# A change to a kernel

A Trainium2 kernel in raw Bass. Each change is traced through the code before it is run; then its result is given, and at the end why.

## The inputs

The reference program's inputs, by name, type and shape:

~~~text
x: float32 [8, 512, 256]
cond_256: float32 [8, 64]
L0_cond_q_right: float32 [4, 64]
L0_cond_spectral_gate: float32 [1, 1, 1, 64]
L0_ffn_W_in: float32 [256, 256]
L0_ffn_b_in: float32 [256]
L0_ffn_W_gate: float32 [256, 8]
L0_ffn_b_gate: float32 [8]
L0_ffn_W1: float32 [8, 256, 1024]
L0_ffn_b1: float32 [8, 1024]
L0_ffn_W2: float32 [8, 1024, 256]
L0_ffn_b2: float32 [8, 256]
L0_ffn_W_out: float32 [256, 256]
L0_ffn_b_out: float32 [256]
~~~

## The kernel

This version passes the check below. Parts that the changes do not touch are left out, as marked.

~~~python
import concourse.bass as bass
from concourse import mybir
from contextlib import ExitStack
def moe_program(nc, x, cond, q_right, gate, W_in, b_in, W_gate, b_gate, W1, b1, W2, b2, W_out, b_out, out):
    f32, f16, bf16, i32 = mybir.dt.float32, mybir.dt.float16, mybir.dt.bfloat16, mybir.dt.int32
    ALU, ACT, AX = mybir.AluOpType, mybir.ActivationFunctionType, mybir.AxisListType
    P = 128
    N, D = x.shape
    E, _, F = W1.shape
    KD, KF = D // P, F // P
    NT = N // P
    K = 2
    TS = 256
    H = TS // P
    NTILE = (K * N + E * (TS - 1)) // TS
    NA = NTILE * H
    CH = D // 4
    NCOND = cond.shape[0]
    XG = 4
    NG = NT // XG
    NP = NT // 2
# ... lines 22 to 28 stand in the diff
        def sb(name, shape, dt):
            return ctx.enter_context(nc.sbuf_tensor(name, shape, dt))
        def sem(name):
            return ctx.enter_context(nc.semaphore(name))
        bank = [ctx.enter_context(nc.psum_tensor(f"bank{i}", [P, 512], f32)) for i in range(8)]
        FB = [bank[i] for i in (0, 1, 6, 7)]
        XB = [bank[i] for i in (2, 3)]
        YB = [bank[i] for i in (4, 5)]
        LB = [bank[i] for i in (6, 7)]
        TB = [bank[i] for i in (2, 3)]
        ZB = [bank[i] for i in (0, 1, 4, 5)]
        w1s = sb("w1s", [P, E, 2, KD, F], f16)
        w2s = sb("w2s", [P, E, 2, KF, D], f16)
        ident = sb("ident", [P, P], f32)
        ones = sb("ones", [P, P], f32)
        ones16 = sb("ones16", [P, P], f16)
        ones3 = sb("ones3", [3, P], bf16)
        before = sb("before", [P, P], f16)
# ... lines 47 to 68 left out
        bT = sb("bT", [P, E * KF + KD], f32)
# ... lines 70 to 72 left out
        def cut1(at, n, pattern, **sizes):
            return front1[:, at:at + n].rearrange(pattern, **sizes)
# ... lines 75 to 81 stand in the diff
        b3f = front1[0:3, 12544:12544 + 3 * D].rearrange("p (q d) -> p q d", q=3)
        b3r = front1[0:3, 13312:13312 + 3 * D // 2].bitcast(bf16).rearrange("p (q d) -> p q d", q=3)
        bin3 = front1[0:3, 13696:13696 + D].bitcast(bf16)
        xt_sb = cut2(0, NT * D, "p (i t k c) -> p i t k c", t=2, k=KD, c=P)
        xt_t = cut2(0, NT * D, "p (t k c) -> p t k c", k=KD, c=P)
# ... lines 87 to 94 left out
        mx = sb("mx", [P, 6, NT], f32)
        route = sb("route", [P, K, NT], f32)
        cnt = sb("cnt", [P, 8, E], f32)
        cnti = sb("cnti", [P, 2, E], i32)
        order_i = sb("order_i", [P, E], i32)
# ... lines 100 to 103 left out
        sloti = sb("sloti", [P, 3, K, NT], i32)
        slot16 = sb("slot16", [P, 2, K, NT], f16)
        ptmp = sb("ptmp", [P, NA], f32)
        dmap = sb("dmap", [P, NA], f32)
        dst = sb("dst", [P, NA], i32)
        src = sb("src", [P, 2, NA], i32)
# ... lines 110 to 126 stand in the diff
        h12 = sb("h12", [P, E, 2], f32)
        kk = sb("kk", [P, 6, E], f32)
# ... lines 129 to 143 stand in the diff
        raw2 = region[:, RR + RAW:RR + 2 * RAW].rearrange("p (k d) -> p k d", k=KF)
        ohb = region[:, 0:K * P * NT // 2].bitcast(f16).rearrange("p (k b c q) -> p k b c q", k=K, c=P, q=2)
        oha = region[:, 4096:4096 + K * NA * NT].bitcast(f16).rearrange("p (k b s c q) -> p k b s c q", k=K, s=2, c=NA,
                                                                        q=2)
        CT = 2
# ... lines 149 to 159 left out
        s_x = [sem(f"x_loaded{i}") for i in range(NG)]
# ... lines 161 to 173 left out
        s_we = sem("weff_copied")
        s_wgp = sem("gate_product")
        s_wg = sem("gate_copied")
# ... lines 177 to 179 left out
        s_zpr, s_zc, s_zsq = sem("z_product"), sem("z_copied"), sem("z_squared")
# ... lines 181 to 185 left out
        s_ord = sem("expert_order_ready")
# ... lines 187 to 193 left out
        s_zm = sem("z_norm_max_product")
        s_sq1, s_sq2 = sem("w1_squared"), sem("w2_squared")
# ... lines 196 to 206 stand in the diff
        s_yp, s_ys = sem("y_product"), sem("y_ready")
        s_sc = [sem(f"rows_scattered{i}") for i in range(2)]
# ... lines 209 to 221 left out
        z_t = zbuf.rearrange("(t p) d -> p t d", p=P)
# ... lines 223 to 229 left out
        def later(i, n):
            return not isinstance(i, int) or i >= n
        GT = NT * P * K // TS // E
# ... lines 233 to 247 left out
        def _(sp):
            for half in range(2):
                rows = slice(half * CH, (half + 1) * CH)
                with nc.allow_non_contiguous_dma(reason="a few hundred words, one per channel"):
                    sp.dma_start(qsrc[rows, 0:4], q_right.rearrange("c q -> q c")).then_inc(s_q, 16)
                    sp.dma_start(qsrc[rows, 4:4 + NCOND], cond.rearrange("c q -> q c")).then_inc(s_q, 16)
                    sp.dma_start(qsrc[rows, 4 + NCOND:5 + NCOND], gate.rearrange("c q -> q c")).then_inc(s_q, 16)
            sp.dma_start(winr[:], W_in.rearrange("(k p) n -> p k n", p=P)).then_inc(s_win, 16)
            sp.dma_start(b3f[:, 0, :], b_in.partition_broadcast(3)).then_inc(s_win, 16)
            sp.dma_start(xin[:, 0:XG], x_t[:, 0:XG, :]).then_inc(s_x[0], 16)
            sp.dma_start(wgr[:], W_gate.rearrange("(k p) n -> p k n", p=P)).then_inc(s_small, 16)
            sp.dma_start(brow[0:E * KF, :], b1.rearrange("e (c p) -> (e c) p", p=P)).then_inc(s_small, 16)
            sp.dma_start(brow[E * KF:E * KF + KD, :], b_in.rearrange("(k p) -> k p", p=P)).then_inc(s_small, 16)
            sp.dma_start(bgr[:], b_gate.rearrange("(a e) -> a e", a=1)).then_inc(s_small, 16)
            for g in range(1, NG):
# ... lines 263 to 279 stand in the diff
                sp.dma_start(xall[:, t], x_t[:, t, :]).then_inc(s_xf, 16)
            sp.wait_ge(s_sc[0], 16 * H * ((NTILE + 1) // 2))
            sp.wait_ge(s_sc[1], 16 * H * (NTILE // 2))
            def load(i, slot):
                sp.wait_ge(s_z, i - (SL - 1))
                sp.dma_start(yin[:, slot], y_t[:, bass.ds(i * CT, CT)]).then_inc(s_yi[slot], 16)
            def store(i):
                sp.wait_ge(s_o, i + 1)
                sp.dma_start(out_t[:, bass.ds(i * CT, CT), :], xall[:, bass.ds(i * CT, CT)]).then_inc(s_st, 16)
            for i in range(SL):
                sp.dma_start(yin[:, i], y_t[:, i * CT:(i + 1) * CT]).then_inc(s_yi[i], 16)
# ... lines 291 to 296 left out
            sp.wait_ge(s_st, 16 * NS)
        @block.gpsimd
        def _(pool):
            chain = [0]
            def link(ins):
                chain[0] += 1
                ins.then_inc(s_pc, 1)
                pool.wait_ge(s_pc, chain[0])
# ... lines 305 to 325 left out
            g.iota(pad_row[:], [[P, NA]], base=K * N + 1, channel_multiplier=1,
                   allow_small_or_imprecise_dtypes=True)
# ... lines 328 to 335 stand in the diff
                pool.wait_ge(s_s, j + 1)
                hx = hf[:, 0:1]
                u, low, k2, k3, k4, k5 = (kk[:, i, j:j + 1] for i in range(6))
                link(g.tensor_copy(h12[:, j, :], hw[:, j, :]))
# ... lines 340 to 346 stand in the diff
                link(g.tensor_scalar(cbits[:, :, 1, j:j + 1], cbits[:, :, 0, j:j + 1], float(1 << 23), None,
                                     ALU.mult))
                g.tensor_tensor(b1p[:, j, :], bT[:, 0:E * KF].rearrange("p (e c) -> p e c", e=E)[
                    :, bass.ds(e, 1), :].rearrange("p e c -> p (e c)"),
                    cbits[:, 2, 1, j:j + 1].bitcast(f32).to_broadcast([P, KF]), ALU.mult).then_inc(s_tab, 1)
            def gather(a):
                for h in range(H):
                    at = src[:, 1, a * H + h:a * H + h + 1]
                    g.indirect_dma_start(out=gx[:, a % 2, h, :], out_offset=None, in_=zbuf,
                                         in_offset=bass.IndirectOffsetOnAxis(ap=at, axis=0)).then_inc(s_g[a % 2], 16)
# ... lines 357 to 366 left out
            gather(1)
            pool.wait_ge(s_ho, 1)
# ... lines 369 to 375 stand in the diff
                if a:
                    scatter(a - 1)
            scatter(NTILE - 1)
            def add_bias(i, slot, j):
                t = bass.ds(i * CT, CT)
                g.tensor_tensor(xall[:, t], xall[:, t], boutb[:].unsqueeze(1).to_broadcast([P, CT, D]),
                                ALU.add).then_inc(s_xb, 1)
# ... lines 383 to 386 left out
        def _(act):
# ... lines 388 to 397 left out
                s.activation(ex[:, t], dl[:, t], ACT.Exp).then_inc(s_exp, 1)
            def z_out(i):
# ... lines 400 to 411 stand in the diff
                             ACT.Square, accum_out=wss[:, 0:1]).then_inc(s_sq1, 1)
            def w2_squares(j):
                act.wait_ge(s_w2, 32 * (j + 1))
                s.activation(w2s[:, j, 0].rearrange("p k f -> p (k f)"), raw2.rearrange("p k f -> p (k f)"),
                             ACT.Square, accum_out=wss[:, 1:2]).then_inc(s_sq2, 1)
            def piece(j, i):
                act.wait_ge(s_s, j + 1)
                raw, high, _, scale = quarter(j, i)
                s.activation(high, raw, ACT.Copy, scale=scale).then_inc(s_wh, 1)
            def copy_logits(g):
                act.wait_ge(s_lgp, g + 1)
                s.activation(lgt[:, g], LB[g][:], ACT.Copy).then_inc(s_lgc, 1)
            for i in range(NP // 2):
                copy_xt(i)
# ... lines 426 to 433 stand in the diff
                z_out(i)
                z_squares(i - 1)
# ... lines 436 to 439 left out
                if i >= 12:
                    piece(0, i - 12)
# ... lines 442 to 451 stand in the diff
                    act.wait_ge(s_tab, j + 1)
                for b in range(4):
                    act.wait_ge(s_mp, a * 4 + (b + 1))
                    if a:
                        act.wait_ge(s_mq, a * 4 + (b - 3))
                    for c in range(2):
                        f = 2 * b + c
                        m = s.activation(midf[:, b, c * TS:(c + 1) * TS], FB[b][:, c * TS:(c + 1) * TS], ACT.Relu,
# ... lines 460 to 467 stand in the diff
                        w2_squares(j + 1)
# ... lines 469 to 476 stand in the diff
                act.wait_ge(s_zp, i + 1)
                if later(i, 2):
                    act.wait_ge(s_op, i - 1)
                s.activation(zt[:, par].rearrange("p t k c -> p (t k c)"), bank[par][:], ACT.Copy).then_inc(s_zt, 1)
            def scale_first(i, slot, j):
# ... lines 482 to 484 left out
                for t in range(CT):
                    m = s.activation(y1r[:, slot % 2, t, :], yin[:, slot, t, 0, :], ACT.Copy,
                                     scale=route[:, 0, bass.ds(i * CT + t, 1)])
# ... lines 488 to 493 left out
        def _(dve):
            v = nc.vector
            chain = [0]
            def link(ins):
                chain[0] += 1
                ins.then_inc(s_dc, 1)
                dve.wait_ge(s_dc, chain[0])
# ... lines 501 to 506 left out
            v.tensor_scalar(nrm[:, 0, :], nrm[:, 2, :], 1e-8, None, ALU.add).then_inc(s_n2, 1)
            LQ = [[0, -1, -2, -3], [1, 0, -3, 2], [2, 3, 0, -1], [3, -2, 1, 0]]
            RQ = [[0, 1, 2, 3], [-1, 0, -3, 2], [-2, 3, 0, -1], [-3, -2, 1, 0]]
            for table, first, signs in ((lq, 4, LQ), (rq, 0, RQ)):
                for i in range(4):
                    for j in range(4):
                        q = signs[i][j]
                        last = v.tensor_scalar(table[:, i, j:j + 1], qsrc[:, first + abs(q):first + abs(q) + 1],
                                               -1.0 if q < 0 else 1.0, None, ALU.mult)
            last.then_inc(s_lr, 1)
# ... lines 517 to 533 left out
            for half in range(2):
                rows = slice(half * CH, (half + 1) * CH)
                for k in range(KD):
                    last = v.tensor_tensor(rt[rows, k, :].rearrange("p (i c) -> p i c", i=4),
                                           bc(mask[rows, :].unsqueeze(1), [CH, 4, CH]),
                                           bc(coef[rows, 2 * k + half, :].unsqueeze(2), [CH, 4, CH]), ALU.mult)
            last.then_inc(s_rt, 1)
            dve.wait_ge(s_btp, 1)
            v.tensor_copy(bT[:], bank[7][:, 0:E * KF + KD]).then_inc(s_bt, 1)
            dve.wait_ge(s_bt, 1)
            v.tensor_copy(binrep[:], bc(bT[:, E * KF:E * KF + KD].unsqueeze(2), [P, KD, P])).then_inc(s_rep, 1)
# ... lines 545 to 553 left out
            v.tensor_copy(bin3[:, D:2 * D], bin3[:, 0:D]).then_inc(s_b3, 1)
            def powers(j, at):
                dve.wait_ge(s_sp, j + 1)
                link(v.tensor_copy(wn[:, j], at))
                link(v.tensor_scalar(hw[:, j], wn[:, j].bitcast(i32), 24, None, ALU.logical_shift_right))
                link(v.tensor_scalar(hk[:, j], hw[:, j], -1.0, 204.0, ALU.mult, ALU.add))
                v.tensor_scalar(s12[:, j], hk[:, j], 23, None, ALU.logical_shift_left).then_inc(s_s, 1)
                dve.wait_ge(s_s, j + 1)
            def piece(j, i):
                raw, high, low, scale = quarter(j, i)
# ... lines 564 to 580 stand in the diff
                t = slice(g * LT, (g + 1) * LT)
                ie = bc(iota_e[:].unsqueeze(1), T3)
                def wide(i):
                    return bc(mx[:, i, t].unsqueeze(2), T3)
                dve.wait_ge(s_lgt, g + 1)
                link(v.tensor_tensor(lg[:, t].rearrange("p (q b) e -> p q b e", q=LQ4),
                                     LB[g][:].rearrange("p (b q e) -> p q b e", b=LT // LQ4, q=LQ4)[:, :, :, 0:E],
                                     bc(bg[:].unsqueeze(1).unsqueeze(1), [P, LQ4, LT // LQ4, E]), ALU.add))
                link(v.tensor_reduce(mx[:, 0, t], lg[:, t], AX.X, ALU.max))
                v.tensor_tensor(dl[:, t], lg[:, t], wide(0), ALU.subtract).then_inc(s_ml, 1)
                dve.wait_ge(s_ml, g + 1)
# ... lines 592 to 597 stand in the diff
                link(v.tensor_tensor(t3[:, t], pr[:, t], wide(2), ALU.is_equal))
                link(v.tensor_tensor(t3[:, t], t3[:, t], ie, ALU.mult))
                link(v.tensor_reduce(mx[:, 1, t], t3[:, t], AX.X, ALU.min))
# ... lines 601 to 609 stand in the diff
            link(v.tensor_tensor_scan(incl[:].rearrange("p e t -> p (e t)"), scan_keep[:].rearrange("p e t -> p (e t)"),
                                      TB[0][:, E * NT:2 * E * NT], 0.0, ALU.mult, ALU.add))
            link(v.scalar_tensor_tensor(cnt[:, 0, :], incl[:, :, NT - 1], float(E), iota_e[:], ALU.mult, ALU.subtract))
            link(v.tensor_tensor(pre[:], bc(cnt[:, 0, :].unsqueeze(1), E8), bc(cnt[:, 0, :].unsqueeze(2), E8),
                                 ALU.is_gt))
            link(v.tensor_reduce(cnt[:, 1, :], pre[:], AX.X, ALU.add))
            link(v.tensor_tensor(pick[:], bc(iota_row[:, 0:E].unsqueeze(2), E8), bc(cnt[:, 1, :].unsqueeze(1), E8),
                                 ALU.is_equal))
# ... lines 618 to 623 stand in the diff
            link(v.tensor_copy(cnt[:, 3, :], cnti[:, 1, :]))
            link(v.tensor_tensor(etmp[:], pre[:], bc(cnt[:, 3, :].unsqueeze(1), E8), ALU.mult))
            link(v.tensor_reduce(cnt[:, 4, :], etmp[:], AX.X, ALU.add))
            link(v.tensor_scalar(cnt[:, 5, :], cnt[:, 4, :], float(TS), None, ALU.mult))
            link(v.tensor_tensor(sv[:], sv[:], bc(cnt[:, 5, :].unsqueeze(2), [P, E, NT]), ALU.add))
            link(v.tensor_tensor(ohs[:], oh[:], bc(sv[:].rearrange("p e t -> p t e").unsqueeze(1), [P, K, NT, E]),
                                 ALU.mult))
            link(v.tensor_reduce(slot[:], ohs[:], AX.X, ALU.add))
            link(v.tensor_copy(sloti[:, 0], slot[:]))
# ... lines 633 to 638 stand in the diff
                c = slot16[:, 0, k, :].rearrange("p (b q) -> p b q", q=2)
# ... lines 640 to 648 stand in the diff
            link(v.tensor_tensor(te[:, 0], bc(iota_row[0:1, 0:NTILE].unsqueeze(2), [1, NTILE, E]),
                                 bc(cnt[0:1, 6, :].unsqueeze(1), [1, NTILE, E]), ALU.is_ge))
            link(v.tensor_reduce(te[:, 1, :, 0], te[:, 0], AX.X, ALU.add))
            v.tensor_scalar(tile_e[:], te[:, 1, :, 0], float(E - 1), None, ALU.min).then_inc(s_te, 1)
            link(v.tensor_tensor(etmp[:], pick[:], bc(hf[:, 1:1 + E].unsqueeze(1), E8), ALU.mult))
# ... lines 654 to 660 stand in the diff
            link(v.scalar_tensor_tensor(ptmp[:], dmap[:], 0.0, pad_row[:], ALU.is_equal, ALU.mult))
            link(v.scalar_tensor_tensor(dst[:], dmap[:], -1.0, ptmp[:], ALU.add, ALU.add))
# ... lines 663 to 668 stand in the diff
            v.tensor_reduce(zmax[:, 0:1], zss[:], AX.X, ALU.max).then_inc(s_zn, 1)
            piece(0, 3)
            dve.wait_ge(s_zt1, 1)
            v.tensor_reduce(ztop[:], LB[0][0:1, 0:P], AX.X, ALU.max).then_inc(s_zt2, 1)
# ... lines 673 to 687 stand in the diff
                if a >= 2:
                    dve.wait_ge(s_sc[par], a // 2 * (16 * H))
                for h in range(H):
                    last = v.scalar_tensor_tensor(ysb[:, par, h, :], YB[par][:, h * D:(h + 1) * D],
# ... lines 692 to 694 left out
                last.then_inc(s_ys, 1)
            def tile(a, par, j):
                for b in range(4):
                    dve.wait_ge(s_mf, a * 4 + (b + 1))
                    v.tensor_copy(mids[:, par, 0, b, :], midf[:, b, :]).then_inc(s_mh, 1)
                    dve.wait_ge(s_mh, a * 4 + (b + 1))
# ... lines 701 to 717 stand in the diff
            y_out(NTILE - 1, 0)
            def finish(i, par):
# ... lines 720 to 722 left out
                v.tensor_tensor(xall[:, t], bank[2 + par][:].rearrange("p (t d) -> p t d", t=CT), xall[:, t],
                                ALU.add).then_inc(s_o, 1)
            def mix(i, slot, j):
# ... lines 726 to 729 left out
                for t in range(CT):
                    last = v.scalar_tensor_tensor(ztok[:, slot % 2, t, :], yin[:, slot, t, 1, :],
                                                  route[:, 1, bass.ds(i * CT + t, 1)], y1r[:, slot % 2, t, :],
                                                  ALU.mult, ALU.add)
                last.then_inc(s_z, 1)
# ... lines 735 to 740 left out
        def _(pe):
            mm, tr = nc.tensor.matmul, nc.tensor.transpose
# ... lines 743 to 745 left out
            tr(bank[7][:, 0:NR], brow[:], ident[0:NR, 0:NR]).then_inc(s_btp, 1)
            def x_pair(i):
                g = 2 * i // XG
                pe.wait_ge(s_x[g], 16)
                if i >= 2:
                    pe.wait_ge(s_xt, i - 1)
                for t in range(2):
                    for k in range(KD):
                        last = tr(TB[i % 2][:, (t * KD + k) * P:(t * KD + k + 1) * P],
                                  xin[:, 2 * i + t, k * P:(k + 1) * P], ident[:])
                last.then_inc(s_xtp, 1)
            def logits_half(g):
                pe.wait_ge(s_xt, (g + 1) * NP // 2)
                for k in range(KD):
                    for q in range(LQ4):
                        t = g * LT + q * (LT // LQ4)
                        last = mm(LB[g][q * (P // LQ4):(q + 1) * (P // LQ4), :], wg[:, k, :],
                                  xt_t[:, t:t + LT // LQ4, k, :], start=(k == 0), stop=(k == KD - 1))
                last.then_inc(s_lgp, 1)
            def logits_t(g):
                pe.wait_ge(s_lgc, g + 1)
                for b in range(LT // LQ4):
                    last = tr(LB[g][:, b * P:(b + 1) * P], lgt[:, g, b * P:(b + 1) * P], ident[:])
# ... lines 769 to 775 stand in the diff
                        last = mm(ZB[i % 4][:, t * D:(t + 1) * D], xt_sb[:, i, t, k, :], weff[:, k, :],
                                  start=False, stop=(k == KD - 1), skip_group_check=True)
                last.then_inc(s_zpr, 1)
            def rows_of_slots(k):
                pe.wait_ge(s_ohu, k + 1)
                pe.wait_ge(s_oh, k + 1)
                for t in range(NT):
                    last = mm(bank[7][:, 0:2 * NA], ohb[:, k, t // 2, :, t % 2], oha[:, k, t // 2, :, :, t % 2],
                              start=(k == 0 and t == 0), stop=(k == K - 1 and t == NT - 1))
                last.then_inc(s_ohp, 1)
# ... lines 786 to 789 left out
            for ki in range(KD):
                for kj in range(KD):
                    mm(bank[1][:, ki * D:(ki + 1) * D], rt[:, kj, ki * P:(ki + 1) * P], winr[:, kj, :],
                       start=(kj == 0), stop=(kj == KD - 1))
            for kd in range(KD):
                for kj in range(KD):
                    last = mm(bank[6][:, kd * D:(kd + 1) * D], winr[:, kj, kd * P:(kd + 1) * P], rt[:, kj, :],
                              start=(kj == 0), stop=(kj == KD - 1))
# ... lines 798 to 805 stand in the diff
                    mm(bank[7][:, 128 + ki * E:128 + (ki + 1) * E], wefft[:, kd, ki * P:(ki + 1) * P], wgr[:, kd, :],
                       start=(kd == 0), stop=(kd == KD - 1))
            pe.wait_ge(s_rep, 1)
            for kd in range(KD):
                mm(bank[7][:, 192:192 + E], binrep[:, kd, :], wgr[:, kd, :], start=(kd == 0), stop=False)
            mm(bank[7][:, 192:192 + E], ones[0:1, :], bgr[:], start=False, stop=True).then_inc(s_wgp, 1)
            for i in range(6, 8):
                x_pair(i)
            def norms(j, at):
                pe.wait_ge(s_sq1, j + 1)
                pe.wait_ge(s_sq2, j + 1)
                mm(at, ones[:], wss[:], start=True, stop=True).then_inc(s_sp, 1)
            pe.wait_ge(s_wg, 1)
# ... lines 819 to 821 left out
                x_pair(i)
# ... lines 823 to 829 stand in the diff
                z_pair(i)
                if i == 2:
                    pe.wait_ge(s_m, LG)
# ... lines 833 to 863 stand in the diff
                    for c in range(2):
                        o = FB[b][:, c * TS:(c + 1) * TS]
                        for k in range(KD):
                            w = w1_at(e, 0, k, 2 * b + c)
                            mm(o, w, xs[:, par, 0, k, :], start=(k == 0), stop=False)
                            mm(o, w, xs[:, par, 1, k, :], start=False, stop=False)
                            last = mm(o, w1_at(e, 1, k, 2 * b + c), xs[:, par, 0, k, :], start=False,
# ... lines 871 to 877 stand in the diff
                for b in range(4):
                    pe.wait_ge(s_mq, a * 4 + (b + 1))
                    for c in range(2):
                        f = 2 * b + c
                        for l, w in ((0, 0), (1, 0), (0, 1)):
                            for h in range(H):
                                last = mm(YB[par][:, h * D:(h + 1) * D],
                                          mids[:, par, l, b, c * TS + h * P:c * TS + (h + 1) * P], w2_at(e, w, f),
                                          start=(f == 0 and l == 0 and w == 0 and h == 0),
                                          stop=(f == KF - 1 and w == 1), skip_group_check=True)
                last.then_inc(s_yp, 1)
# ... lines 889 to 907 stand in the diff
                pe.wait_ge(s_zt, i + 1)
                if later(i, 2):
                    pe.wait_ge(s_o, i - 1)
                for t in range(CT):
                    for k in range(KD):
                        last = mm(bank[2 + par][:, t * D:(t + 1) * D], zt[:, par, t, k, :], wout[:, k, :],
                                  start=(k == 0), stop=(k == KD - 1))
                last.then_inc(s_op, 1)
            def mix_t(i, slot, j):
# ... lines 917 to 919 left out
                for t in range(CT):
                    for k in range(KD):
                        last = tr(bank[slot % 2][:, (t * KD + k) * P:(t * KD + k + 1) * P],
                                  ztok[:, slot % 2, t, k * P:(k + 1) * P], ident[:])
                last.then_inc(s_zp, 1)
# ... lines 925 to 950 left out
~~~

## The check

Each version is built for the chip and then run in the instruction-level simulator with its race detector on. The run must end, and the outputs must be finite and agree with the reference within bounds. A version can fail by a data race, a semaphore race, a deadlock, NaN or inf, wrong values, a read of memory that it has not written, or a refusal by the build. The simulator fills memory that was never written with NaN and refuses most reads of bytes that still belong to an earlier tile.

## Change 1, to the kernel above

~~~diff
--- before.py
+++ after.py
@@ -22,7 +22,7 @@
     LG = 2
     LQ4 = 4
     LT = NT // LG
-    zbuf = nc.dram_tensor("z_by_token", (N, D), f32, kind="Internal").ap()
+    zbuf = nc.dram_tensor("z_by_token", (N, 2 * D), f16, kind="Internal").ap()
     ybuf = nc.dram_tensor("y_by_choice", (K * N + NTILE * TS, D), f32, kind="Internal").ap()
     ctx = ExitStack()
     with ctx:
@@ -75,7 +75,8 @@
         def cut2(at, n, pattern, **sizes):
             return front2[:, at:at + n].rearrange(pattern, **sizes)
         xin = cut1(0, NT * D, "p (t d) -> p t d", t=NT)
-        zst = cut1(8192, 4 * 2 * D, "p (s c) -> p s c", s=4)
+        zst = cut1(8192, 4 * 2 * D, "p (s c) -> p s c", s=4).bitcast(f16).rearrange(
+            "p s (t l d) -> p s t l d", t=2, l=2)
         rt, weff, wefft = (cut1(10240 + i * KD * D, KD * D, "p (k d) -> p k d", k=KD) for i in range(3))
         binrep = cut1(11776, KD * P, "p (k d) -> p k d", k=KD)
         winr = cut1(12032, KD * D, "p (k d) -> p k d", k=KD)
@@ -110,17 +111,23 @@
         tile_e = sb("tile_e", [1, NTILE], i32)
         te = front2[0:1, 8192:8192 + 2 * NTILE * E].rearrange("p (s a e) -> p s a e", s=2, a=NTILE)
         zss = sb("zss", [P, NT // 2], f32)
+        xmax = sb("xmax", [P, NG + 2], f32)
+        xtop = sb("xtop", [1, 1], f32)
+        zbd = sb("zbd", [P, 4], f32)
         zmax = sb("zmax", [P, 2], f32)
         ztop = sb("ztop", [1, 1], f32)
         wss = sb("wss", [P, 2], f32)
-        bss = sb("bss", [P, E], f32)
+        bss = sb("bss", [P, E + 2], f32)
+        binsq = sb("binsq", [P, KD], f32)
         sq = sb("sq", [P, E, 2], f32)
         hw = sb("hw", [P, E, 2], i32)
         hk = sb("hk", [P, E, 2], i32)
         s12 = sb("s12", [P, E, 2], i32)
         wn = sb("wn", [P, E, 2], f32)
-        sqo = sb("sqo", [P, 1 + E], f32)
+        sqo = sb("sqo", [P, 3 + E], f32)
         ho = sb("ho", [P, 1 + E], i32)
+        hz = sb("hz", [P, 1], i32)
+        hzf = sb("hzf", [P, 4], f32)
         sx = sb("sx", [P, 2], i32)
         hf = sb("hf", [P, 1 + E], f32)
         hbr = sb("hbr", [P, 3, E], f32)
@@ -129,15 +136,16 @@
         cbits = sb("cbits", [P, 3, 2, E], i32)
         b1p = sb("b1p", [P, E, KF], f32)
         b1sq = sb("b1sq", [P, E, KF], f32)
-        zj = sb("zj", [P, 2 * D], f16)
+        zj = sb("zj", [P, 2 * D], bf16)
         RAW = KD * F
         region = sb("region", [P, (3 * KF + 2 * KD) * TS + 4 * H * D + 2 * RAW], f32)
         midf = region[:, 0:KF * TS].rearrange("p (b c) -> p b c", b=4)
         xs = region[:, KF * TS:(KF + 2 * KD) * TS].bitcast(f16).rearrange("p (s l k t) -> p s l k t", s=2, l=2, k=KD)
+        xsr = region[:, KF * TS:(KF + 2 * KD) * TS].bitcast(f16).rearrange("p (s m t) -> p s m t", s=2, m=2 * KD)
         mids = region[:, (KF + 2 * KD) * TS:(3 * KF + 2 * KD) * TS].bitcast(f16).rearrange(
             "p (s l b c) -> p s l b c", s=2, l=2, b=4)
         RG = (3 * KF + 2 * KD) * TS
-        gx = region[:, RG:RG + 2 * H * D].rearrange("p (s h d) -> p s h d", s=2, h=H)
+        gx = region[:, RG:RG + 2 * H * D].bitcast(f16).rearrange("p (s h d) -> p s h d", s=2, h=H)
         ysb = region[:, RG + 2 * H * D:RG + 4 * H * D].rearrange("p (s h d) -> p s h d", s=2, h=H)
         RR = RG + 4 * H * D
         raw1 = region[:, RR:RR + RAW].rearrange("p (k f) -> p k f", k=KD)
@@ -196,11 +204,15 @@
         s_sp, s_s = sem("norms_summed"), sem("powers_ready")
         s_wh, s_wl = sem("weights_high"), sem("weights_low")
         s_bsq = sem("b1_squared")
+        s_xmx, s_xm1 = sem("x_max_ready"), sem("x_max_transposed")
+        s_xm2, s_xm3 = sem("x_top_ready"), sem("x_top_spread")
+        s_wsq = sem("weff_squared")
+        s_sx = sem("z_scale_ready")
+        s_zlo = sem("z_split")
         s_ho = sem("exponents_ready")
         s_tab = sem("tables_ready")
         s_g = [sem(f"rows_gathered{i}") for i in range(2)]
-        s_tp = sem("rows_transposed")
-        s_xh, s_xl = sem("rows_high"), sem("rows_low")
+        s_xd = [sem(f"rows_turned{i}") for i in range(2)]
         s_mp = sem("mid_product")
         s_mf = sem("mid_relu")
         s_mh, s_mq = sem("mid_high"), sem("mid_split")
@@ -263,17 +275,40 @@
                 sp.dma_start(xin[:, g * XG:(g + 1) * XG], x_t[:, g * XG:(g + 1) * XG, :]).then_inc(s_x[g], 16)
             sp.dma_start(wout[:], W_out.rearrange("(k p) n -> p k n", p=P)).then_inc(s_late, 16)
             sp.dma_start(boutb[:], b_out.partition_broadcast(P)).then_inc(s_late, 16)
-            sp.wait_ge(s_ord, 1)
-            for j in range(E):
+            def load_w1(j):
                 e = sp.value_load(order_i[0:1, j:j + 1], min_val=0, max_val=E - 1)
                 if j:
                     sp.wait_ge(s_wl, 4 * j - 2)
                 sp.dma_start(raw1[:], W1[bass.ds(e, 1)].rearrange("e (k p) f -> p (e k) f", p=P)).then_inc(s_w1, 16)
+            def load_w2(j):
+                e = sp.value_load(order_i[0:1, j:j + 1], min_val=0, max_val=E - 1)
                 if j:
                     sp.wait_ge(s_wl, 4 * j)
                 sp.dma_start(raw2[:], W2[bass.ds(e, 1)].rearrange("e (k p) f -> p (e k) f", p=P)).then_inc(s_w2, 16)
                 sp.dma_start(b2b[:, j, :], b2[bass.ds(e, 1), :].rearrange("e d -> (e d)").partition_broadcast(P)
                              ).then_inc(s_w2, 16)
+            def turn(a):
+                sp.wait_ge(s_g[a % 2], 16 * H * (a // 2 + 1))
+                if a >= 2:
+                    sp.wait_ge(s_mp, 4 * (a - 1))
+                for h in range(H):
+                    sp.dma_start(xsr[:, a % 2, :, h * P:(h + 1) * P], gx[:, a % 2, h, :], transpose=True
+                                 ).then_inc(s_xd[a % 2], 16)
+            sp.wait_ge(s_ord, 1)
+            load_w1(0)
+            load_w2(0)
+            turn(0)
+            turn(1)
+            load_w1(1)
+            load_w2(1)
+            for a in range(NTILE):
+                if a + 2 < NTILE:
+                    turn(a + 2)
+                j = a // GT + 2
+                if a % GT == 1 and j < E:
+                    load_w1(j)
+                if a % GT == 2 and j < E:
+                    load_w2(j)
             sp.wait_ge(s_mp, 4 * NTILE)
             for c in range(4):
                 t = slice(c * NT // 4, (c + 1) * NT // 4)
@@ -328,8 +363,8 @@
             link(g.memset(scan_keep[:], 1.0))
             g.memset(scan_keep[:, :, 0:1], 0.0).then_inc(s_const, 1)
             for i in range(NP):
-                pool.wait_ge(s_zc, i + 1)
-                pool.dma_start(z_t[:, 2 * i:2 * i + 2, :], zst[:, i % 4].rearrange("p (t d) -> p t d", t=2)
+                pool.wait_ge(s_zlo, i + 1)
+                pool.dma_start(z_t[:, 2 * i:2 * i + 2, :], zst[:, i % 4].rearrange("p t l d -> p t (l d)")
                                ).then_inc(s_zst[i % 4], 16)
             def table(j):
                 e = pool.value_load(order_i[0:1, j:j + 1], min_val=0, max_val=E - 1)
@@ -340,7 +375,7 @@
                 link(g.tensor_scalar(u, h12[:, j, 0:1], hx, None, ALU.add))
                 link(g.tensor_scalar(low, u, hbr[:, 1, j:j + 1], 0.0, ALU.subtract, ALU.max))
                 link(g.tensor_scalar(k2, low, hbr[:, 2, j:j + 1], -1.0, ALU.subtract, ALU.mult))
-                link(g.tensor_scalar(k3, u, k2, 127.0 - 154.0, ALU.add, ALU.add))
+                link(g.tensor_scalar(k3, h12[:, j, 0:1], k2, hzf[:, 1:2], ALU.add, ALU.add))
                 link(g.tensor_scalar(k4, h12[:, j, 1:2], k2, 127.0 - 77.0, ALU.subtract, ALU.add))
                 link(g.tensor_scalar(k5, k2, 127.0, None, ALU.add))
                 link(g.tensor_scalar(cbits[:, :, 0, j:j + 1], kk[:, 3:6, j:j + 1], 1.0, 254.0, ALU.max, ALU.min))
@@ -369,7 +404,7 @@
             table(0)
             for a in range(NTILE):
                 if a + 2 < NTILE:
-                    pool.wait_ge(s_tp, a + 1)
+                    pool.wait_ge(s_xd[a % 2], 16 * H * (a // 2 + 1))
                     gather(a + 2)
                 if a % GT == 2 and a // GT + 1 < E:
                     table(a // GT + 1)
@@ -400,12 +435,14 @@
                 act.wait_ge(s_zpr, i + 1)
                 if i >= 4:
                     act.wait_ge(s_zst[i % 4], 16 * (i // 4))
-                s.activation(zst[:, i % 4], ZB[i % 4][:], ACT.Copy).then_inc(s_zc, 1)
+                s.activation(zst[:, i % 4, :, 0, :], ZB[i % 4][:].rearrange("p (t d) -> p t d", t=2), ACT.Copy,
+                             scale=sx[:, 0:1].bitcast(f32)).then_inc(s_zc, 1)
             def z_squares(i):
                 act.wait_ge(s_zc, i + 1)
                 if i:
                     act.wait_ge(s_zsq, i)
-                s.activation(zj[:], zst[:, i % 4], ACT.Square, accum_out=zss[:, i:i + 1]).then_inc(s_zsq, 1)
+                s.activation(zj[:].rearrange("p (t d) -> p t d", t=2), zst[:, i % 4, :, 0, :], ACT.Square,
+                             accum_out=zss[:, i:i + 1]).then_inc(s_zsq, 1)
             def w1_squares(j):
                 act.wait_ge(s_w1, 16 * (j + 1))
                 s.activation(w1s[:, j, 0].rearrange("p k f -> p (k f)"), raw1.rearrange("p k f -> p (k f)"),
@@ -426,8 +463,14 @@
             copy_logits(0)
             for i in range(NP // 2, NP):
                 copy_xt(i)
+                if i == 9:
+                    act.wait_ge(s_we, 1)
+                    s.activation(zj[:], weff.rearrange("p k d -> p (k d)"), ACT.Square,
+                                 accum_out=bss[:, E + 1:E + 2]).then_inc(s_wsq, 1)
             exp(0)
             copy_logits(1)
+            act.wait_ge(s_sx, 1)
+            act.wait_ge(s_wsq, 1)
             z_out(0)
             exp(1)
             for i in range(1, NP):
@@ -442,10 +485,6 @@
             z_squares(NP - 1)
             act.wait_ge(s_te, 1)
             act.wait_ge(s_ho, 1)
-            def rows_high(a, par):
-                act.wait_ge(s_tp, a + 1)
-                s.activation(xs[:, par, 0].rearrange("p k t -> p (k t)"), XB[par][:], ACT.Copy,
-                             scale=sx[:, 0:1].bitcast(f32)).then_inc(s_xh, 1)
             def tile(a, par, j):
                 r = act.value_load(tile_e[0:1, a:a + 1], min_val=0, max_val=E - 1)
                 if a % GT == 0 and j < E:
@@ -460,8 +499,6 @@
                                          bias=b1p[:, bass.ds(r, 1), f:f + 1].rearrange("p e c -> p (e c)"),
                                          scale=cbits[:, 0, 1, bass.ds(r, 1)].bitcast(f32))
                     m.then_inc(s_mf, 1)
-                if 0 < a < NTILE - 1:
-                    rows_high(a + 1, 1 - par)
                 if j + 1 < E:
                     if a % GT == 0:
                         w1_squares(j + 1)
@@ -469,8 +506,6 @@
                     if 0 < a % GT < 3:
                         for i in range(2):
                             piece(j + 1, 2 * (a % GT - 1) + i)
-            rows_high(0, 0)
-            rows_high(1, 1)
             for a in range(NTILE):
                 tile(a, a % 2, a // GT)
             def copy_mix(i, par):
@@ -564,17 +599,50 @@
                 dve.wait_ge(s_wh, 4 * j + i + 1)
                 v.scalar_tensor_tensor(low, raw, scale, high, ALU.mult, ALU.subtract).then_inc(s_wl, 1)
             link(v.tensor_tensor(b1sq[:].rearrange("p e c -> p (e c)"), bT[:, 0:E * KF], bT[:, 0:E * KF], ALU.mult))
-            v.tensor_reduce(bss[:], b1sq[:], AX.X, ALU.add).then_inc(s_bsq, 1)
+            link(v.tensor_tensor(binsq[:], bT[:, E * KF:E * KF + KD], bT[:, E * KF:E * KF + KD], ALU.mult))
+            v.tensor_reduce(bss[:, E:E + 1], binsq[:], AX.X, ALU.add)
+            v.tensor_reduce(bss[:, 0:E], b1sq[:], AX.X, ALU.add).then_inc(s_bsq, 1)
+            def x_max(g):
+                dve.wait_ge(s_x[g], 16)
+                v.tensor_reduce(xmax[:, g:g + 1], xin[:, g * XG:(g + 1) * XG].rearrange("p t d -> p (t d)"), AX.X,
+                                ALU.max, apply_absolute_value=True).then_inc(s_xmx, 1)
+            for g in range(3):
+                x_max(g)
             dve.wait_ge(s_wep, 1)
             v.tensor_copy(weff.rearrange("p k d -> p (k d)"), bank[1][:])
             v.tensor_copy(wefft.rearrange("p k d -> p (k d)"), bank[6][:]).then_inc(s_we, 1)
             dve.wait_ge(s_wgp, 1)
             v.tensor_copy(wg[:, :, 0:E], bank[7][:, 128:128 + KD * E].rearrange("p (k e) -> p k e", k=KD))
-            v.tensor_copy(sqo[:, 1:1 + E], bank[7][:, 256:256 + E])
             v.tensor_copy(bg[:], bank[7][:, 192:192 + E]).then_inc(s_wg, 1)
-            dve.wait_ge(s_wg, 1)
-            link(v.tensor_scalar(ho[:, 1:1 + E], sqo[:, 1:1 + E].bitcast(i32), 24, None, ALU.logical_shift_right))
-            link(v.tensor_copy(hf[:, 1:1 + E], ho[:, 1:1 + E]))
+            for g in range(3, NG):
+                x_max(g)
+            dve.wait_ge(s_xmx, NG)
+            link(v.tensor_reduce(xmax[:, NG:NG + 1], xmax[:, 0:NG], AX.X, ALU.max))
+            v.tensor_tensor(xmax[:, NG + 1:NG + 2], xmax[:, NG:NG + 1], xmax[:, NG:NG + 1], ALU.mult).then_inc(s_xmx, 1)
+            dve.wait_ge(s_xm1, 1)
+            v.tensor_reduce(xtop[:], bank[5][0:1, 0:P], AX.X, ALU.max).then_inc(s_xm2, 1)
+            def z_scale():
+                dve.wait_ge(s_xm3, 1)
+                v.tensor_copy(sqo[:, 1:3 + E], bank[5][:, 256:256 + E + 2])
+                link(v.tensor_scalar(zbd[:, 0:1], bank[5][:, 192:193], 2.0 * D, None, ALU.mult))
+                link(v.tensor_tensor(zbd[:, 1:2], zbd[:, 0:1], sqo[:, 2 + E:3 + E], ALU.mult))
+                link(v.scalar_tensor_tensor(zbd[:, 2:3], sqo[:, 1 + E:2 + E], 2.0, zbd[:, 1:2], ALU.mult, ALU.add))
+                link(v.tensor_scalar(hz[:], zbd[:, 2:3].bitcast(i32), 24, None, ALU.logical_shift_right))
+                v.tensor_scalar(ho[:, 1:1 + E], sqo[:, 1:1 + E].bitcast(i32), 24, None, ALU.logical_shift_right)
+                link(v.tensor_scalar(sx[:, 1:2], hz[:], -1.0, 204.0, ALU.mult, ALU.add))
+                v.tensor_scalar(sx[:, 0:1], sx[:, 1:2], 23, None, ALU.logical_shift_left).then_inc(s_sx, 1)
+                dve.wait_ge(s_sx, 1)
+                v.tensor_copy(hf[:, 1:1 + E], ho[:, 1:1 + E])
+                link(v.tensor_copy(hzf[:, 0:1], hz[:]))
+                link(v.tensor_scalar(hzf[:, 1:2], hzf[:, 0:1], 127.0 - 154.0, None, ALU.add))
+                link(v.tensor_scalar(hzf[:, 2:3], hzf[:, 0:1], -77.0, None, ALU.add))
+            def z_low(i):
+                dve.wait_ge(s_zc, i + 1)
+                for t in range(2):
+                    last = v.scalar_tensor_tensor(zst[:, i % 4, t, 1, :], ZB[i % 4][:, t * D:(t + 1) * D],
+                                                  sx[:, 0:1].bitcast(f32), zst[:, i % 4, t, 0, :], ALU.mult,
+                                                  ALU.subtract)
+                last.then_inc(s_zlo, 1)
             T3 = [P, LT, E]
             dve.wait_ge(s_wg, 1)
             for g in range(LG):
@@ -592,6 +660,8 @@
                 link(v.scalar_tensor_tensor(t3[:, t], dl[:, t], 0.0, ie, ALU.is_equal, ALU.mult))
                 link(v.tensor_reduce(mx[:, 1, t], t3[:, t], AX.X, ALU.min))
                 link(v.tensor_tensor(oh[:, 0, t], ie, wide(1), ALU.is_equal))
+                if g == 0:
+                    z_scale()
                 dve.wait_ge(s_exp, g + 1)
                 link(v.scalar_tensor_tensor(pr[:, t], oh[:, 0, t], -2.0, ex[:, t], ALU.mult, ALU.add))
                 link(v.tensor_reduce(mx[:, 2, t], pr[:, t], AX.X, ALU.max))
@@ -601,9 +671,8 @@
                 link(v.tensor_tensor(oh[:, 1, t], ie, wide(1), ALU.is_equal))
                 v.tensor_tensor(m16[:, :, t].rearrange("p e t -> p t e"), oh[:, 0, t], oh[:, 1, t], ALU.add
                                 ).then_inc(s_m, 1)
-            link(v.tensor_scalar(mx[:, 3, :], mx[:, 2, :], 1.0, None, ALU.add))
-            link(v.reciprocal(route[:, 0, :], mx[:, 3, :]))
-            v.tensor_tensor(route[:, 1, :], route[:, 0, :], mx[:, 2, :], ALU.mult)
+            for i in range(2):
+                z_low(i)
             E8 = [P, E, E]
             dve.wait_ge(s_rank, 1)
             rk = TB[0][:].rearrange("p (s e t) -> p s e t", s=2, e=E)
@@ -618,6 +687,7 @@
             link(v.tensor_tensor(etmp[:], pick[:], bc(iota_row[:, 0:E].unsqueeze(1), E8), ALU.mult))
             link(v.tensor_reduce(cnt[:, 2, :], etmp[:], AX.X, ALU.add))
             v.tensor_copy(order_i[:], cnt[:, 2, :]).then_inc(s_ord, 1)
+            z_low(2)
             v.tensor_tensor(sv[:], incl[:], rk[:, 0], ALU.add)
             link(v.tensor_scalar(cnti[:, 0, :], incl[:, :, NT - 1], float(TS - 1), None, ALU.add))
             link(v.tensor_scalar(cnti[:, 1, :], cnti[:, 0, :], TS.bit_length() - 1, None, ALU.logical_shift_right))
@@ -633,6 +703,8 @@
             link(v.tensor_scalar(sloti[:, 1], sloti[:, 0], P.bit_length() - 1, None, ALU.logical_shift_right))
             link(v.tensor_scalar(sloti[:, 2], sloti[:, 0], P - 1, None, ALU.bitwise_and))
             link(v.tensor_copy(slot16[:], sloti[:, 1:3]))
+            for i in range(3, 6):
+                z_low(i)
             NB = NT // 2
             for k in range(K):
                 u = slot16[:, 1, k, :].rearrange("p (b q) -> p b q", q=2)
@@ -640,9 +712,12 @@
                 tt = t16[:].rearrange("p (b q) -> p b q", q=2)
                 v.tensor_tensor(ohb[:, k], bc(iota16[:].unsqueeze(1), [P, NB, P, 2]),
                                 bc(u.unsqueeze(2), [P, NB, P, 2]), ALU.is_equal).then_inc(s_ohu, 1)
+                z_low(6 + 3 * k)
                 link(v.tensor_tensor(ohc[:], bc(iota16[:, 0:NA].unsqueeze(1), [P, NB, NA, 2]),
                                      bc(c.unsqueeze(2), [P, NB, NA, 2]), ALU.is_equal))
+                z_low(7 + 3 * k)
                 v.tensor_tensor(oha[:, k, :, 0], ohc[:], bc(tt.unsqueeze(2), [P, NB, NA, 2]), ALU.mult)
+                z_low(8 + 3 * k)
                 v.tensor_scalar(oha[:, k, :, 1], ohc[:], pid[:, k:k + 1], None, ALU.mult).then_inc(s_oh, 1)
                 dve.wait_ge(s_oh, k + 1)
             link(v.tensor_tensor(cnt[:, 6, :], cnt[:, 4, :], cnt[:, 3, :], ALU.add))
@@ -654,7 +729,9 @@
             link(v.tensor_reduce(hbr[:, 0, :], etmp[:], AX.X, ALU.add))
             v.tensor_scalar(hbr[:, 1, :], hbr[:, 0, :], 62.0, None, ALU.add)
             link(v.tensor_scalar(hbr[:, 2, :], hbr[:, 0, :], -1.0, 76.0, ALU.mult, ALU.add))
+            z_low(12)
             powers(0, TB[1][:, 0:2])
+            z_low(13)
             dve.wait_ge(s_ohp, K)
             link(v.tensor_copy(ptmp[:], bank[7][:, NA:2 * NA]))
             link(v.scalar_tensor_tensor(dmap[:], bank[7][:, 0:NA], float(K * P), ptmp[:], ALU.mult, ALU.add))
@@ -663,6 +740,8 @@
             link(v.tensor_scalar(src[:, 0, :], dmap[:], -1.0, 0.0, ALU.add, ALU.max))
             v.tensor_scalar(src[:, 1, :], src[:, 0, :], K.bit_length() - 1, None,
                             ALU.logical_shift_right).then_inc(s_idx, 1)
+            z_low(14)
+            z_low(15)
             for i in range(3):
                 piece(0, i)
             dve.wait_ge(s_zsq, NP)
@@ -673,15 +752,11 @@
             dve.wait_ge(s_zm, 1)
             link(v.tensor_copy(zmax[:, 1:2], LB[0][:, 0:1]))
             link(v.tensor_scalar(ho[:, 0:1], zmax[:, 1:2].bitcast(i32), 24, None, ALU.logical_shift_right))
-            v.tensor_copy(hf[:, 0:1], ho[:, 0:1])
-            link(v.tensor_scalar(sx[:, 1:2], ho[:, 0:1], -1.0, 204.0, ALU.mult, ALU.add))
-            v.tensor_scalar(sx[:, 0:1], sx[:, 1:2], 23, None, ALU.logical_shift_left).then_inc(s_ho, 1)
-            dve.wait_ge(s_ho, 1)
-            def rows_low(a, par):
-                dve.wait_ge(s_xh, a + 1)
-                v.scalar_tensor_tensor(xs[:, par, 1].rearrange("p k t -> p (k t)"), XB[par][:],
-                                       sx[:, 0:1].bitcast(f32), xs[:, par, 0].rearrange("p k t -> p (k t)"),
-                                       ALU.mult, ALU.subtract).then_inc(s_xl, 1)
+            link(v.tensor_copy(hzf[:, 3:4], ho[:, 0:1]))
+            v.tensor_tensor(hf[:, 0:1], hzf[:, 3:4], hzf[:, 2:3], ALU.add).then_inc(s_ho, 1)
+            link(v.tensor_scalar(mx[:, 3, :], mx[:, 2, :], 1.0, None, ALU.add))
+            link(v.reciprocal(route[:, 0, :], mx[:, 3, :]))
+            v.tensor_tensor(route[:, 1, :], route[:, 0, :], mx[:, 2, :], ALU.mult)
             def y_out(a, par):
                 r = dve.value_load(tile_e[0:1, a:a + 1], min_val=0, max_val=E - 1)
                 dve.wait_ge(s_yp, a + 1)
@@ -701,17 +776,13 @@
                     v.tensor_tensor(mids[:, par, 1, b, :], midf[:, b, :], mids[:, par, 0, b, :],
                                     ALU.subtract).then_inc(s_mq, 1)
                     if b == 2 and a % GT == 1 and j + 1 < E:
-                        powers(j + 1, XB[par][:, 0:2])
-                if 0 < a < NTILE - 1:
-                    rows_low(a + 1, 1 - par)
+                        powers(j + 1, XB[0][:, 0:2])
                 if 0 < a % GT < 3 and j + 1 < E:
                     for i in range(2):
                         piece(j + 1, 2 * (a % GT - 1) + i)
                 if a:
                     y_out(a - 1, 1 - par)
             dve.wait_ge(s_te, 1)
-            rows_low(0, 0)
-            rows_low(1, 1)
             dve.wait_ge(s_tab, 1)
             for a in range(NTILE):
                 tile(a, a % 2, a // GT)
@@ -769,7 +840,9 @@
                 last.then_inc(s_lgt, 1)
             def z_pair(i):
                 if i >= 4:
-                    pe.wait_ge(s_zc, i - 3)
+                    pe.wait_ge(s_zlo, i - 3)
+                if i == 3:
+                    pe.wait_ge(s_sx, 1)
                 mm(ZB[i % 4][:], ones3[:], bin3[:], start=True, stop=False, skip_group_check=True)
                 for t in range(2):
                     for k in range(KD):
@@ -798,8 +871,6 @@
             last.then_inc(s_wep, 1)
             for i in range(4, 6):
                 x_pair(i)
-            pe.wait_ge(s_bsq, 1)
-            mm(bank[7][:, 256:256 + E], ones[:], bss[:], start=True, stop=True)
             pe.wait_ge(s_we, 1)
             for ki in range(KD):
                 for kd in range(KD):
@@ -823,7 +894,14 @@
             logits_t(0)
             for i in range(12, NP):
                 x_pair(i)
+            pe.wait_ge(s_xmx, NG + 1)
+            tr(bank[5][0:1, 0:P], xmax[:, NG + 1:NG + 2], ident[:]).then_inc(s_xm1, 1)
             logits_half(1)
+            pe.wait_ge(s_xm2, 1)
+            pe.wait_ge(s_bsq, 1)
+            pe.wait_ge(s_wsq, 1)
+            mm(bank[5][:, 256:256 + E + 2], ones[:], bss[:], start=True, stop=True)
+            mm(bank[5][:, 192:193], ones[0:1, :], xtop[:], start=True, stop=True).then_inc(s_xm3, 1)
             z_pair(0)
             logits_t(1)
             for i in range(1, NP):
@@ -833,31 +911,22 @@
                     m_et = m16[:].rearrange("p e t -> p (e t)")
                     mm(TB[0][:, 0:E * NT], before[:], m_et, start=True, stop=True)
                     mm(TB[0][:, E * NT:2 * E * NT], ones16[:], m_et, start=True, stop=True).then_inc(s_rank, 1)
-                if i == 9:
+                if i == 11:
                     rows_of_slots(0)
-                if i == 10:
+                if i == 12:
                     norms(0, TB[1][:, 0:2])
-                if i == 11:
+                if i == 13:
                     rows_of_slots(1)
             pe.wait_ge(s_zn, 1)
             tr(LB[0][0:1, 0:P], zmax[:, 0:1], ident[:]).then_inc(s_zt1, 1)
             pe.wait_ge(s_zt2, 1)
             mm(LB[0][:, 0:1], ones[0:1, :], ztop[:], start=True, stop=True).then_inc(s_zm, 1)
-            def rows_t(a, par, count):
-                pe.wait_ge(s_g[par], count * (16 * H))
-                if later(a, 2):
-                    pe.wait_ge(s_xl, a - 1)
-                for k in range(KD):
-                    for h in range(H):
-                        last = tr(XB[par][:, k * TS + h * P:k * TS + (h + 1) * P], gx[:, par, h, k * P:(k + 1) * P],
-                                  ident[:])
-                last.then_inc(s_tp, 1)
             def w1_at(e, l, k, c):
                 return w1s[:, bass.ds(e, 1), l, k, c * P:(c + 1) * P].rearrange("p e f -> p (e f)")
             def w2_at(e, l, c):
                 return w2s[:, bass.ds(e, 1), l, c, :].rearrange("p e f -> p (e f)")
-            def first_layer(a, par, e, rank=None):
-                pe.wait_ge(s_xl, a + 1)
+            def first_layer(a, par, e, count, rank=None):
+                pe.wait_ge(s_xd[par], count * (16 * H))
                 for b in range(4):
                     if later(a, 1):
                         pe.wait_ge(s_mf, a * 4 + (b - 3))
@@ -871,7 +940,7 @@
                                       stop=(k == KD - 1))
                     last.then_inc(s_mp, 1)
                     if b == 1 and rank is not None:
-                        norms(rank, XB[par][:, 0:2])
+                        norms(rank, XB[0][:, 0:2])
             def second_layer(a, par, e):
                 if later(a, 2):
                     pe.wait_ge(s_ys, a - 1)
@@ -889,19 +958,18 @@
             def expert(a):
                 return pe.value_load(tile_e[0:1, bass.ds(a, 1)], min_val=0, max_val=E - 1)
             def tile(a, par, g, t):
+                e = expert(a)
                 if t == 0 and (not isinstance(a, int) or g < E):
                     pe.wait_ge(s_wl, g * 4 + 4)
                 split = not isinstance(a, int) or g + 1 < E
-                first_layer(a, par, expert(a), g + 1 if t == 1 and split else None)
-                if t == 2 and split:
-                    pe.wait_ge(s_s, g + 2)
-                if not isinstance(a, int) or 0 < a < NTILE - 1:
-                    rows_t(a + 1, 1 - par, g * (GT // 2) + ((t + 1) // 2 + 1))
+                first_layer(a, par, e, g * (GT // 2) + (t // 2 + 1), g + 1 if t == 1 and split else None)
                 if later(a, 1):
-                    second_layer(a - 1, 1 - par, expert(a - 1))
-            rows_t(0, 0, 1)
-            rows_t(1, 1, 1)
+                    last = expert(a - 1)
+                    if t == 2 and split:
+                        pe.wait_ge(s_s, g + 2)
+                    second_layer(a - 1, 1 - par, last)
             pe.wait_ge(s_te, 1)
+            pe.wait_ge(s_ho, 1)
             tiles(pe, tile)
             second_layer(NTILE - 1, 0, expert(NTILE - 1))
             def project(i, par):
~~~

### Trace

1. Hunks in order.
- `zbuf` becomes (N, 2D) f16. `zst` is the same bytes seen as f16 `[s, t, l, d]`.
- New small tiles: `xmax`, `xtop`, `zbd`, `binsq`, `hz`, `hzf`. `bss` and `sqo` grow by two columns, and `zj` turns bf16.
- New view `xsr`; `gx` becomes f16.
- Semaphores `s_tp`, `s_xh`, `s_xl` go. `s_xmx`, `s_xm1..3`, `s_wsq`, `s_sx`, `s_zlo`, `s_xd[2]` come.
- SP: weight loads are split and interleaved with `turn(a)`, a transposing DMA.
- Pool: waits on `s_zlo` and `s_xd`; `k3` uses `hzf`.
- ACT: `z_out` scales, `weff` is squared, `rows_high` goes.
- DVE: `x_max`, `z_scale`, `z_low` added; `rows_low` removed; `route` moved later.
- PE: bank 5 takes the norm products, `z_pair` waits change, `rows_t` is removed.

2. Sizes. A bank holds 2D = 512, so D=256 and KD=2. `z_low` runs to 15, so NP=16, NT=32, NG=8. The visible bank layout fits E=8 and KF=8, giving GT=4, NTILE=39, NA=78. `zst` is 4×512 f32 = 4×1024 f16 = 2·2·256 per slot. `gx` is 1024 f32 = 2048 f16 = 2·2·512, so one `gx[:, s, h, :]` is [128, 512]. `xsr` has m = 4 blocks. The source row is (l d) and m = (l k), so block m = l·2+k of the transpose is what `xs[:, s, l, k, :]` reads. The new tiles are about a hundred bytes.

3. Is the transposing DMA legal? It is issued from SP, on 2-byte data, to SBUF, with 128 partitions; the xs base (2048 words) and the 256-byte h step are 32-byte aligned. The Trainium skill's DMA page warns of two transposing streams in flight together. All transposes here sit on SP and the Pool gathers do not transpose, so there is one stream. Whether the builder takes a [128, 4, 128] destination for a [128, 512] source the Trainium skill does not say.

4. Ring of `gx` and `xs`. `turn(0)` waits `s_g[0]` ≥ 32, the full count of two gathers. Pool waits `s_xd[0]` ≥ 32 before `gather(2)`, so `gx` slot 0 has been read. `turn(2)` waits `s_g[0]` ≥ 64 and `s_mp` ≥ 4, which is tile 0's first layer, so `xs` slot 0 is free. `turn(38)` waits `s_mp` ≥ 148 = 4·37, tile 36 done. PE count for a=4g+t is 2g + t//2 + 1 = a//2+1; a=7 gives 4, hence 128. Can a later turn's increments meet an earlier wait? `turn(a+2)` needs Pool past its wait on `turn(a)` and PE past tile a, so no.

5. Aliasing. `oha` covers words 4096 to 9088 of `region` and `gx` 7168 to 8192; `ohb` covers xs words 2048 to 3072. Their last readers are `rows_of_slots`. DVE waits `s_ohp` K before producing `s_idx`. Pool's wait before `gather(0)` lies in left-out lines; the added code does not alter what it must order, and `turn` follows the gathers.

6. SP order for a cycle. `load_w1(1)` after `turn(1)` wants `s_wl` ≥ 2, from DVE pieces before the tiles. At a=1: `turn(3)`, then `load_w1(2)` wants `s_wl` ≥ 6, set by `piece(1,0..1)` at DVE tile 1. That needs `powers(1)`, PE `norms(1)` at tile 1, and ACT's squares, fed by `load_w1(1)` and `load_w2(1)`, already issued. `turn(4)` behind it is first needed at PE tile 4. At a=2 `load_w2(2)` wants 8, set at DVE tile 2, while `turn(4)` is already queued. The same offsets hold for every group; the last load is j=7 at a=21 and 22.

7. The scale chain. DVE `x_max` increments `s_xmx` eight times and the square makes nine; PE waits NG+1 = 9. The transpose goes to bank 5, DVE reads after `s_xm1`, PE writes again after `s_xm2`. The second `start=True` in the bank clears bits, not the data in 256..265, so `sqo` gets its ten columns. `z_pair(3)` owns bank 5 and waits `s_sx`, raised after DVE's reads. PE's `s_wsq` comes from ACT at i=9 after `s_we`; `x_pair(9)` stands behind that same `s_we` on PE, so no cycle. `exp(0)` needs `s_ml` 1, which DVE gives before `z_scale`.

8. The split of z. `z_out(i)` waits `s_zst[i%4]`, `z_low(i)` waits `s_zc`, Pool waits `s_zlo`. Thus the slot's old DMA is over before either half is written, and both halves are in before the store. `z_pair(4)` waits `s_zlo` ≥ 1, so ACT and DVE are both off bank 0.

9. DVE placement against PE. `z_low(0),(1)` follow the `s_m` loop; `z_out(1)` needs only `z_pair(1)` and `exp(1)`. `s_ord` precedes `z_low(2)`. `rows_of_slots(0)` after `z_pair(11)` wants `s_oh` 1, behind `z_low(8)`, needing `z_pair(8)`. `powers(0)` follows `z_low(12)`; ACT does `z_out(12)` before `piece(0,0)` waits for `s_s`. `norms(0)` is after `z_pair(12)`, which wants `s_zlo` 9. `rows_of_slots(1)` at i=13 serves the `s_ohp` wait that follows `z_low(13)`. `z_pair(15)` wants 12. No loop closes; ACT lines 436-439 are unseen.

10. Values. Bound² = 2D·xmax²·‖W‖² + 2‖b‖² is a valid bound on z². With hz = bits>>24, the scale is 2^(77-hz), so scaled |z| stays below about 2^14.5, inside f16. Squares go to bf16, with the f32 sum in `zss`. The scaled norm exponent is ho = true + 77 − hz, and `hzf2` = hz−77 restores it in `hf[:,0:1]`. `k3` replaces hx by hz through `hzf1` = hz−27, matching the new `sx`. A loose bound costs some range, but the low half still sits well above f16's floor.

11. Removed waits. `first_layer(0)` writes banks 0, 1, 6, 7 and `second_layer` later 4, 5; the new `pe.wait_ge(s_ho, 1)` stands after `z_low(15)`, the `zmax` reads and the `dmap` reads. `norms` in `first_layer` moves to `XB[0]` every time: `powers(j+1)` reads it, and `pe.wait_ge(s_s, g + 2)` at t=2 comes before the next `norms`. The late `route` precedes DVE's `s_mh` and `s_mq`, and ACT waits `s_mq` long before `scale_first`. `zj` is shared by the weff squares and `z_squares(0)`; `act.wait_ge(s_wsq, 1)` separates them. `z_low` has one PSUM input, which is legal on DVE.

12. Weighing. No printed line leads to a fault. The riskiest new access is the SP transpose into `xs`; `sp.wait_ge(s_mp, 4 * (a - 1))` and the wait on `s_g` close its ordering, while its shape handling stays an open builder matter. The forecast is a pass.

Verdict before the run: it passes the check (chance of passing: 73 in 100).

### Result

The version passed the check. It also gave the right result on a Trainium2 chip.

## Why change 1 passed

A near version failed with a data race:

~~~text
PsumBankConflict: PSUM bank conflict (core 0): PE WRITE(bank5) and the earlier DVE READ(bank5) both use PSUM bank 5, partitions 0-31, and nothing orders them: the earlier instruction is DVE instruction #85 and engine PE is only synchronized with DVE instructions through #84.
Prior Instruction I-5169 : DVE TensorReduce wait:S[x_max_transposed]>=1 out=[dt.float32@xtop_set:[[1, 1], [1, 1]]] in=[dt.float32@bank5_set:[[512, 1], [1, 128]]] op=AluOpType.max axis=AxisListType.X  update:S[x_top_ready]++1
[cut]
~~~

From that version to this one:

~~~diff
--- before.py
+++ after.py
@@ -898,8 +898,8 @@
             tr(bank[5][0:1, 0:P], xmax[:, NG + 1:NG + 2], ident[:]).then_inc(s_xm1, 1)
             logits_half(1)
+            pe.wait_ge(s_xm2, 1)
             pe.wait_ge(s_bsq, 1)
             pe.wait_ge(s_wsq, 1)
             mm(bank[5][:, 256:256 + E + 2], ones[:], bss[:], start=True, stop=True)
-            pe.wait_ge(s_xm2, 1)
             mm(bank[5][:, 192:193], ones[0:1, :], xtop[:], start=True, stop=True).then_inc(s_xm3, 1)
             z_pair(0)
@@ -959,12 +959,14 @@
                 return pe.value_load(tile_e[0:1, bass.ds(a, 1)], min_val=0, max_val=E - 1)
             def tile(a, par, g, t):
+                e = expert(a)
                 if t == 0 and (not isinstance(a, int) or g < E):
                     pe.wait_ge(s_wl, g * 4 + 4)
                 split = not isinstance(a, int) or g + 1 < E
-                first_layer(a, par, expert(a), g * (GT // 2) + (t // 2 + 1), g + 1 if t == 1 and split else None)
-                if t == 2 and split:
-                    pe.wait_ge(s_s, g + 2)
+                first_layer(a, par, e, g * (GT // 2) + (t // 2 + 1), g + 1 if t == 1 and split else None)
                 if later(a, 1):
-                    second_layer(a - 1, 1 - par, expert(a - 1))
+                    last = expert(a - 1)
+                    if t == 2 and split:
+                        pe.wait_ge(s_s, g + 2)
+                    second_layer(a - 1, 1 - par, last)
             pe.wait_ge(s_te, 1)
             pe.wait_ge(s_ho, 1)
~~~

The place easiest to break is bank 5. DVE reads the transposed maxima there with `v.tensor_reduce(xtop[:], bank[5][0:1, 0:P], ...)`, and PE then writes two matmuls into the same bank. In this version `pe.wait_ge(s_xm2, 1)` precedes both. The reduce carries the `s_xm2` increment, so PE writes only after the read is complete.

In the near version that wait stood between the two matmuls. The first, `mm(bank[5][:, 256:256 + E + 2], ...)`, came after the transpose's wait on `s_xmx` and was gated further only by `s_xt` in `logits_half(1)`, `s_bsq` and `s_wsq`. `s_xmx` and `s_bsq` are raised by DVE instructions before the reduce and `s_xt` and `s_wsq` by ACT, so none of them covers the reduce. The message says exactly this: the read is DVE #85, PE was synchronized through #84, and the reduce itself updates `x_top_ready`. The PE write is not named in the printed part, but it can only be that matmul: between the transpose and the wait on `s_xm2`, PE's only other writes are those of `logits_half(1)`, which go to bank 7. The other hunk only moves the `expert` loads ahead of waits and does not touch this order.

Columns 256 to 265 and 0 to 127 are disjoint, but that does not help. The deciding rule, in the message and in the Trainium skill's PSUM page, goes by bank and 32-partition quadrant, not by address. On trn2 that page reports PE writes against VectorE reads as an error even at disjoint columns. The near version on a chip: not run.

The return path is closed too: `z_pair(3)` waits on `s_sx`, raised after DVE's reads of these two products.

The trace in hindsight. The forecast was right. Step 7 decided it: "DVE reads after `s_xm1`, PE writes again after `s_xm2`" is the order whose absence broke the near version. It gave the order without saying that disjoint columns of one bank still conflict.

The recount agrees: NTILE 39, NA 78, `s_mp` 148 for `turn(38)`, `s_xd` 128 at a=7, `s_wl` 6 and 8, `s_zlo` 9 and 12.

Step 3 left the [128, 4, 128] transpose destination open; the pass and the right result on the chip settle it. Step 5 rested on left-out Pool lines before `gather(0)`, and step 9 on unseen ACT lines; no deadlock or race arose there in the run.

To carry over. When a change puts several small PE results and a DVE read in one PSUM bank, check that PE waits for the read before its first later write to that bank and quadrant, whichever columns that write uses. A wait placed before a later write comes too late.
